# A change to a kernel

A Trainium2 kernel in Tile. Each change is traced through the code before it is run; then its result is given, and at the end why.

## The inputs

The reference program's inputs, by name, type and shape:

~~~text
x: float32 [16, 128, 512]
ctx_2048: float32 [16, 128, 512]
L0_xattn_Wq: float32 [128, 128]
L0_xattn_bq: float32 [128]
L0_xattn_Wk: float32 [128, 128]
L0_xattn_bk: float32 [128]
L0_xattn_Wv: float32 [128, 128]
L0_xattn_bv: float32 [128]
L0_xattn_Wo: float32 [128, 128]
L0_xattn_bo: float32 [128]
L0_ffn_gate_w: float32 [32, 512]
L0_ffn_w_gate_proj: float32 [32, 192, 512]
L0_ffn_w_up_proj: float32 [32, 192, 512]
L0_ffn_w_down_proj: float32 [32, 512, 192]
~~~

## The kernel

This version passes the check below.

~~~python
from contextlib import ExitStack
import numpy as np
import concourse.bass as bass
import concourse.tile as tile
from concourse import mybir
from concourse.masks import make_identity
from concourse._compat import with_exitstack
F32 = mybir.dt.float32
I32 = mybir.dt.int32
AF = mybir.ActivationFunctionType
ALU = mybir.AluOpType
AX = mybir.AxisListType
PSUM = bass.MemoryType.PSUM
P = 128
B, C, T = 16, 128, 512
HEADS, HD = 8, 16
NG, HPG = 2, 4
SLOT = 32
NT = T // P
E, I, TOPK = 32, 192, 8
IR = I - P
NK = T // P
GB = 4
NGRP = B // GB
CAP = 576
HALF = CAP // 2
NB = CAP // 32
NM = -(-CAP // P)
NSLOT = E * CAP
ZROWS = 9
FAR = float(1 << 20)
EPS = 1e-5
VW = HPG * (P + HD)
LOWEST = -3.0e38
@with_exitstack
def kernel_body(
    ctx: ExitStack,
    tc: tile.TileContext,
    x: bass.AP,
    c: bass.AP,
    wqk: bass.AP,
    bqk: bass.AP,
    wvo: bass.AP,
    bv: bass.AP,
    bo: bass.AP,
    rope: bass.AP,
    gate: bass.AP,
    route_c: bass.AP,
    wgu: bass.AP,
    wd: bass.AP,
    out: bass.AP,
):
    nc = tc.nc
    const = ctx.enter_context(tc.tile_pool(name="const", bufs=1))
    wpool = ctx.enter_context(tc.tile_pool(name="weights", bufs=3))
    dram = ctx.enter_context(tc.tile_pool(name="dram", bufs=1, space=bass.MemoryType.DRAM))
    xall = dram.tile([B * P, T], F32, tag="xall", name="xall")
    xslot = dram.tile([NSLOT, T], F32, tag="xslot", name="xslot")
    yslot = dram.tile([NSLOT, T], F32, tag="yslot", name="yslot")
    xs = [const.tile([P, T], F32, tag=f"x{b}", name=f"x{b}") for b in range(B)]
    slots = [const.tile([P, TOPK], I32, tag=f"slot{b}", name=f"slot{b}") for b in range(B)]
    w8 = [const.tile([P, TOPK], F32, tag=f"w8_{b}", name=f"w8_{b}") for b in range(B)]
    wover = const.tile([P, B, E], F32, tag="wover", name="wover")
    taken = [const.tile([P, E], F32, tag=f"taken{i}", name=f"taken{i}") for i in range(2)]
    nc.vector.memset(taken[0], 0.0)
    ident = const.tile([P, P], F32, tag="ident", name="ident")
    make_identity(nc, ident)
    eps = const.tile([P, 1], F32, tag="eps", name="eps")
    nc.vector.memset(eps, EPS)
    for b in range(GB):
        nc.sync.dma_start(xs[b], x[b])
    wqk_sb = const.tile([P, 2, 2, NG, P], F32, tag="wqk", name="wqk_sb")
    nc.sync.dma_start(wqk_sb, wqk)
    bqk_sb = const.tile([P, 2, 2, NG], F32, tag="bqk", name="bqk_sb")
    nc.sync.dma_start(bqk_sb, bqk)
    rope_sb = const.tile([P, 2, T], F32, tag="rope", name="rope_sb")
    nc.sync.dma_start(rope_sb, rope)
    wvo_sb = const.tile([P, 2, C], F32, tag="wvo", name="wvo_sb")
    nc.sync.dma_start(wvo_sb, wvo)
    bv_sb = const.tile([P, NT, C], F32, tag="bv", name="bv_sb")
    nc.sync.dma_start(bv_sb, bv)
    bo_sb = const.tile([P, 1], F32, tag="bo", name="bo_sb")
    nc.sync.dma_start(bo_sb, bo)
    gate_sb = const.tile([P, NK, E], F32, tag="gate", name="gate_sb")
    route_sb = const.tile([P, 2 * P + E], F32, tag="route", name="route_sb")
    def load_expert(e, name):
        wgu_sb = wpool.tile([P, NK, 2 * I], F32, tag="wgu", name=f"wgu{name}")
        wd_sb = wpool.tile([P, 2, T], F32, tag="wd", name=f"wd{name}")
        nc.sync.dma_start(wgu_sb, wgu[e])
        nc.sync.dma_start(wd_sb, wd[e])
        return wgu_sb, wd_sb
    with ExitStack() as actx:
        keep = actx.enter_context(tc.tile_pool(name="keep", bufs=1))
        io = actx.enter_context(tc.tile_pool(name="io", bufs=2))
        qk = actx.enter_context(tc.tile_pool(name="qk", bufs=2))
        pp = actx.enter_context(tc.tile_pool(name="pp", bufs=3))
        small = actx.enter_context(tc.tile_pool(name="small", bufs=4))
        ps_s = actx.enter_context(tc.tile_pool(name="ps_s", bufs=2, space=PSUM))
        ps_m = actx.enter_context(tc.tile_pool(name="ps_m", bufs=4, space=PSUM))
        vpads = []
        for i in range(2):
            vp = keep.tile([P, NT, NG, VW], F32, tag=f"vpad{i}", name=f"vpad{i}")
            nc.gpsimd.memset(vp, 0.0)
            for sc in range(NT):
                nc.gpsimd.memset(
                    vp[:, sc].rearrange("p g (j w) -> p g j w", w=P + HD)[:, :, :, 64 : 64 + HD], 1.0
                )
            vpads.append(vp)
        zeros = keep.tile([P, ZROWS * T], F32, tag="zeros", name="zeros")
        nc.gpsimd.memset(zeros, 0.0)
        for r in range(0, NSLOT, P * ZROWS):
            nc.scalar.dma_start(
                xslot[r : r + P * ZROWS, :].rearrange("(p r) t -> p (r t)", r=ZROWS), zeros
            )
        maxes = []
        for i in range(2):
            mc = keep.tile([P, NT, HPG, SLOT], F32, tag=f"maxes{i}", name=f"maxes{i}")
            nc.gpsimd.memset(mc, 0.0)
            maxes.append(mc)
        def norm_stats(grp, which):
            mv = small.tile([P, GB, 2], F32, tag=f"mv{which}", name=f"mv{which}_{grp}", bufs=2)
            for i in range(GB):
                st = small.tile([P, 6], F32, tag="bnst", name=f"st{which}_{grp}_{i}")
                nc.vector.bn_stats(st, xs[grp * GB + i])
                nc.vector.bn_aggr(mv[:, i, :], st)
            std = small.tile([P, GB], F32, tag="std", name=f"std{which}_{grp}", bufs=2)
            nc.scalar.activation(std, mv[:, :, 1], AF.Sqrt, bias=eps, scale=1.0)
            rstd = small.tile([P, GB], F32, tag=f"rstd{which}", name=f"rstd{which}_{grp}", bufs=2)
            nc.vector.reciprocal(rstd, std)
            return mv, rstd
        def normed(b, stats, which):
            mv, rstd = stats
            i = b % GB
            xn = io.tile([P, T], F32, tag="xn", name=f"xn{which}_{b}")
            nc.vector.tensor_scalar(
                xn, xs[b], mv[:, i, 0:1], rstd[:, i : i + 1], ALU.subtract, ALU.mult
            )
            return xn
        def values(b, cb):
            ps = ps_m.tile([P, T], F32, tag="m", name=f"psv_{b}")
            for sc in range(NT):
                nc.tensor.matmul(
                    ps[:, sc * C : (sc + 1) * C],
                    cb[:, sc * P : (sc + 1) * P],
                    wvo_sb[:, 0, :],
                    start=True,
                    stop=True,
                )
            v3 = ps.rearrange("p (s g j w) -> p s g j w", s=NT, g=NG, j=HPG)
            b3 = bv_sb.rearrange("p s (g j w) -> p s g j w", g=NG, j=HPG)
            for g in range(NG):
                nc.vector.tensor_tensor(
                    vpads[b % 2][:, :, g, :].rearrange("p s (j w) -> p s j w", w=P + HD)[:, :, :, 0:HD],
                    v3[:, :, g],
                    b3[:, :, g],
                    ALU.add,
                )
        def project(b, g, side, src):
            parts = []
            for var in range(2):
                ps = ps_m.tile([P, T], F32, tag="m", name=f"psp_{b}_{g}_{side}_{var}")
                nc.tensor.matmul(ps, wqk_sb[:, side, var, g, :], src, start=True, stop=True)
                t = qk.tile([P, T], F32, tag=f"part{var}", name=f"part_{b}_{g}_{side}_{var}")
                nc.vector.scalar_tensor_tensor(
                    t, ps, bqk_sb[:, side, var, g : g + 1], rope_sb[:, var, :], ALU.add, ALU.mult
                )
                parts.append(t)
            r = qk.tile([P, T], F32, tag=f"qk{side}", name=f"qk_{b}_{g}_{side}")
            nc.gpsimd.tensor_tensor(r, parts[0], parts[1], ALU.add)
            return r
        def unit_maxes(b, g, q, k):
            mc = maxes[g]
            for tt in range(NT):
                for jp in range(HPG // 2):
                    s = ps_s.tile([P, 2, T], F32, tag="s", name=f"s1_{b}_{g}_{tt}_{jp}")
                    for i in range(2):
                        rows = slice((2 * jp + i) * SLOT, (2 * jp + i + 1) * SLOT)
                        nc.tensor.matmul(
                            s[:, i, :], q[rows, tt * P : (tt + 1) * P], k[rows, :], start=True, stop=True
                        )
                    nc.vector.tensor_reduce(mc[:, tt, 2 * jp : 2 * jp + 2, HD], s, AX.X, ALU.max)
                    yield
            ps = ps_m.tile([P, T], F32, tag="m", name=f"psmx_{b}_{g}")
            for tt in range(NT):
                nc.tensor.transpose(
                    ps[:, tt * P : (tt + 1) * P], mc[:, tt].rearrange("p j w -> p (j w)"), ident
                )
            qa = qk.tile([P, T], F32, tag="qa", name=f"qa_{b}_{g}")
            nc.vector.tensor_tensor(qa, q, ps, ALU.subtract)
            return qa
        def unit_attend(b, g, qa, k, oT):
            av = ps_m.tile([P, T], F32, tag="m", name=f"av_{b}_{g}")
            pend = None
            def weigh(sc, jp, pr):
                for i in range(2):
                    j = 2 * jp + i
                    nc.tensor.matmul(
                        av,
                        vpads[b % 2][:, sc, g, j * P : (j + 1) * P],
                        pr[:, i, :],
                        start=(sc == 0 and jp == 1 and i == 0),
                        stop=(sc == NT - 1 and jp == 0 and i == 1),
                    )
            for sc in range(NT):
                for jp in reversed(range(HPG // 2)):
                    s = ps_s.tile([P, 2, T], F32, tag="s", name=f"s2_{b}_{g}_{sc}_{jp}")
                    for i in range(2):
                        rows = slice((2 * jp + i) * SLOT, (2 * jp + i + 1) * SLOT)
                        nc.tensor.matmul(
                            s[:, i, :], k[rows, sc * P : (sc + 1) * P], qa[rows, :], start=True, stop=True
                        )
                    pr = pp.tile([P, 2, T], F32, tag="p", name=f"p_{b}_{g}_{sc}_{jp}")
                    nc.scalar.activation(pr, s, AF.Exp, scale=HD**-0.5)
                    if pend is not None:
                        weigh(*pend)
                    pend = (sc, jp, pr)
                    yield
            weigh(*pend)
            r = io.tile([64, T], F32, tag="rden", name=f"rden_{b}_{g}")
            nc.vector.reciprocal(r, av[64:128, :])
            nc.vector.tensor_tensor(oT[g * 64 : (g + 1) * 64, :], av[0:64, :], r, ALU.mult)
        def project_out(b, oT):
            ps = ps_m.tile([P, T], F32, tag="m", name=f"pso_{b}")
            nc.tensor.matmul(ps, wvo_sb[:, 1, :], oT, start=True, stop=True)
            nc.vector.scalar_tensor_tensor(xs[b], ps, bo_sb[:, 0:1], xs[b], ALU.add, ALU.add)
        def route(b, stats):
            xn = normed(b, stats, 2)
            nc.sync.dma_start(xall[b * P : (b + 1) * P, :], xn)
            ps = ps_m.tile([P, T], F32, tag="m", name=f"pst_{b}")
            for kk in range(NK):
                nc.tensor.transpose(
                    ps[:, kk * P : (kk + 1) * P], xn[:, kk * P : (kk + 1) * P], ident
                )
            xt = io.tile([P, NK, P], F32, tag="xt", name=f"xt_{b}")
            nc.scalar.copy(xt, ps.rearrange("p (k t) -> p k t", k=NK))
            pl = ps_m.tile([P, T], F32, tag="m", name=f"psl_{b}")
            for kk in range(NK):
                nc.tensor.matmul(
                    pl[:, 0:E], xt[:, kk, :], gate_sb[:, kk, :], start=(kk == 0), stop=(kk == NK - 1)
                )
            lg = small.tile([P, E], F32, tag="lg", name=f"lg_{b}")
            nc.vector.tensor_copy(lg, pl[:, 0:E])
            top = small.tile([P, TOPK], F32, tag="top", name=f"top_{b}")
            nc.vector.max(top, lg)
            rest = small.tile([P, E], F32, tag="rest", name=f"rest_{b}")
            nc.vector.match_replace(rest, top, lg, LOWEST)
            chosen = small.tile([P, E], F32, tag="chosen", name=f"chosen_{b}")
            nc.vector.tensor_tensor(chosen, lg, rest, ALU.not_equal)
            pr = ps_m.tile([P, T], F32, tag="m", name=f"psr_{b}")
            nc.tensor.matmul(pr[:, 0:E], route_sb[:, 0:P], chosen, start=True, stop=False)
            nc.tensor.matmul(pr[:, 0:E], route_sb[:, P : 2 * P], taken[b % 2], start=False, stop=True)
            nc.vector.tensor_tensor(taken[(b + 1) % 2], taken[b % 2], chosen, ALU.add)
            fits = small.tile([P, E], F32, tag="fits", name=f"fits_{b}")
            nc.vector.scalar_tensor_tensor(fits, pr[:, 0:E], float(CAP), chosen, ALU.is_lt, ALU.mult)
            key = small.tile([P, E], F32, tag="key", name=f"key_{b}")
            nc.vector.tensor_tensor(key, pr[:, 0:E], route_sb[:, 2 * P : 2 * P + E], ALU.add)
            nc.vector.tensor_tensor(key, key, fits, ALU.mult)
            key8 = small.tile([P, TOPK], F32, tag="key8", name=f"key8_{b}")
            nc.vector.max(key8, key)
            far = small.tile([P, TOPK], F32, tag="far", name=f"far_{b}")
            nc.vector.tensor_scalar(far, key8, 0.0, FAR, ALU.is_equal, ALU.mult)
            nc.vector.scalar_tensor_tensor(slots[b], key8, -1.0, far, ALU.add, ALU.add)
            for k in range(TOPK):
                put = nc.gpsimd.indirect_dma_start(
                    out=xslot,
                    out_offset=bass.IndirectOffsetOnAxis(ap=slots[b][:, k : k + 1], axis=0),
                    in_=xn,
                    in_offset=None,
                    bounds_check=NSLOT - 1,
                    oob_is_err=False,
                )
                tc.declare_no_dep(put.ins, group="puts", reason="no slot is given twice")
                tc.add_to_no_dep_group("puts", put.ins)
            ntop = small.tile([P, 1], F32, tag="ntop", name=f"ntop_{b}")
            nc.vector.tensor_scalar_mul(ntop, top[:, 0:1], -1.0)
            ex = small.tile([P, E], F32, tag="ex", name=f"ex_{b}")
            nc.scalar.activation(ex, lg, AF.Exp, bias=ntop, scale=1.0)
            num = small.tile([P, E], F32, tag="num", name=f"num_{b}")
            nc.vector.tensor_tensor(num, ex, chosen, ALU.mult)
            den = small.tile([P, 1], F32, tag="den", name=f"den_{b}")
            nc.vector.tensor_reduce(den, num, AX.X, ALU.add)
            rden = small.tile([P, 1], F32, tag="rd", name=f"rd_{b}")
            nc.vector.reciprocal(rden, den)
            w = small.tile([P, E], F32, tag="w", name=f"w_{b}")
            nc.vector.tensor_scalar_mul(w, num, rden)
            wf = small.tile([P, E], F32, tag="wf", name=f"wf_{b}")
            nc.vector.tensor_tensor(wf, w, fits, ALU.mult)
            nc.vector.tensor_tensor(wover[:, b, :], w, wf, ALU.subtract)
            same = small.tile([P, TOPK, E], F32, tag="same", name=f"same_{b}", bufs=2)
            nc.vector.tensor_tensor(
                same,
                key.unsqueeze(1).to_broadcast([P, TOPK, E]),
                key8.unsqueeze(2).to_broadcast([P, TOPK, E]),
                ALU.is_equal,
            )
            nc.vector.tensor_tensor(same, same, wf.unsqueeze(1).to_broadcast([P, TOPK, E]), ALU.mult)
            nc.vector.tensor_reduce(w8[b], same, AX.X, ALU.add)
        stats1 = norm_stats(0, 1)
        pend = None
        oTs = {}
        def finish(unit):
            b, g, qa, k = unit
            if g == 0:
                oTs[b] = io.tile([P, T], F32, tag="oT", name=f"oT_{b}")
            yield from unit_attend(b, g, qa, k, oTs[b])
            if g == NG - 1:
                project_out(b, oTs.pop(b))
                if b % GB == GB - 1:
                    grp = b // GB
                    stats2 = norm_stats(grp, 2)
                    for bb in range(grp * GB, (grp + 1) * GB):
                        route(bb, stats2)
        for b in range(B):
            if b == 0:
                nc.sync.dma_start(gate_sb, gate)
                nc.sync.dma_start(route_sb, route_c)
            cb = io.tile([P, T], F32, tag="ctx", name=f"ctx_{b}", bufs=3)
            nc.sync.dma_start(cb, c[b])
            if b + GB < B:
                nc.sync.dma_start(xs[b + GB], x[b + GB])
            if b == GB - 1:
                ready = [load_expert(e, e) for e in range(3)]
            if b % GB == 0 and b:
                stats1 = norm_stats(b // GB, 1)
            xn = normed(b, stats1, 1)
            values(b, cb)
            for g in range(NG):
                q = project(b, g, 0, xn)
                k = project(b, g, 1, cb)
                last = finish(pend) if pend is not None else iter(())
                ahead = unit_maxes(b, g, q, k)
                while True:
                    try:
                        next(ahead)
                    except StopIteration as done:
                        pend = (b, g, done.value, k)
                        break
                    next(last, None)
                for _ in last:
                    pass
        for _ in finish(pend):
            pass
    xp = ctx.enter_context(tc.tile_pool(name="xp", bufs=2))
    hp = ctx.enter_context(tc.tile_pool(name="h", bufs=2))
    sp = ctx.enter_context(tc.tile_pool(name="silu", bufs=3))
    gp = ctx.enter_context(tc.tile_pool(name="gather", bufs=8))
    ps_u = ctx.enter_context(tc.tile_pool(name="ps_u", bufs=2, space=PSUM))
    ps_o = ctx.enter_context(tc.tile_pool(name="ps_o", bufs=2, space=PSUM))
    pf = ps_o.tile([P, T], F32, tag="y", name="ps_count")
    nc.tensor.matmul(pf[:, 0:E], route_sb[:, P : 2 * P], taken[B % 2], start=True, stop=True)
    most = const.tile([P, 1], F32, tag="most", name="most")
    nc.vector.tensor_reduce(most, pf[:, 0:E], AX.X, ALU.max)
    over = const.tile([P, 1], I32, tag="over", name="over")
    nc.vector.tensor_scalar(over, most, float(CAP), None, ALU.is_gt)
    def turned(rows, n, name):
        xg = xp.tile([P, CAP // 32, P], F32, tag="xg", name=f"xg{name}")
        xt = xp.tile([P, NK, CAP], F32, tag="xt", name=f"xt{name}")
        for a in range(4):
            nc.sync.dma_start(
                xg[32 * a : 32 * (a + 1), 0 : n // 32, :],
                rows[:, a * P : (a + 1) * P].rearrange("(b j) q -> j b q", j=32),
            )
        nc.vector.transpose(
            xt[:, :, 0:n].rearrange("p c (b j) -> p b c j", j=32),
            xg[:, 0 : n // 32, :].rearrange("p b (c i) -> p b c i", i=32),
        )
        return xt
    def expert(w, xt, n, name, emit):
        wgu_sb, wd_sb = w
        half = n // 2
        h1 = hp.tile([P, CAP], F32, tag="h1", name=f"h1_{name}")
        h2 = hp.tile([P, CAP], F32, tag="h2", name=f"h2_{name}")
        for hf in range(2):
            cols = slice(hf * half, (hf + 1) * half)
            ps = []
            for ch in range(3):
                p = ps_u.tile([P, T], F32, tag=f"u{ch}", name=f"psu_{name}_{hf}_{ch}")
                for kk in range(NK):
                    nc.tensor.matmul(
                        p[:, 0:half],
                        wgu_sb[:, kk, ch * P : (ch + 1) * P],
                        xt[:, kk, cols],
                        start=(kk == 0),
                        stop=(kk == NK - 1),
                    )
                ps.append(p)
            s1 = sp.tile([P, HALF], F32, tag="s1", name=f"s1_{name}_{hf}")
            nc.scalar.activation(s1[:, 0:half], ps[0][:, 0:half], AF.Silu)
            nc.vector.tensor_tensor(h1[:, cols], ps[1][:, 0:half], s1[:, 0:half], ALU.mult)
            s2 = sp.tile([P, HALF], F32, tag="s2", name=f"s2_{name}_{hf}")
            nc.scalar.activation(s2[IR:P, 0:half], ps[2][0:IR, 0:half], AF.Silu)
            lo = hf * half
            while lo < (hf + 1) * half:
                hi = min((lo // P + 1) * P, (hf + 1) * half)
                to = IR * (lo // P % 2)
                at = slice(lo - hf * half, hi - hf * half)
                nc.vector.tensor_tensor(
                    h2[to : to + IR, lo:hi], ps[2][IR:P, at], s2[IR:P, at], ALU.mult
                )
                lo = hi
        for m0 in range(0, -(-n // P), 2):
            ys = []
            for m in range(m0, min(m0 + 2, -(-n // P))):
                k = min(P, n - m * P)
                y = ps_o.tile([P, T], F32, tag="y", name=f"psy_{name}_{m}")
                nc.tensor.matmul(
                    y[0:k, :], h1[:, m * P : m * P + k], wd_sb[:, 0, :], start=True, stop=False
                )
                ys.append((m, k, y))
            for m, k, y in ys:
                to = IR * (m % 2)
                nc.tensor.matmul(
                    y[0:k, :],
                    h2[to : to + IR, m * P : m * P + k],
                    wd_sb[to : to + IR, 1, :],
                    start=False,
                    stop=True,
                )
            for m, k, y in ys:
                emit(m, k, y)
    for e in range(E):
        w = ready[e] if e < 3 else load_expert(e, e)
        xt = turned(xslot[e * CAP : (e + 1) * CAP, :], CAP, f"_{e}")
        yb = hp.tile([P, NM, T], F32, tag="yb", name=f"yb_{e}")
        def keep_rows(m, k, y):
            if m % 2:
                nc.vector.tensor_copy(yb[0:k, m, :], y[0:k, :])
            else:
                nc.scalar.copy(yb[0:k, m, :], y[0:k, :])
        expert(w, xt, CAP, f"{e}", keep_rows)
        full = CAP // P
        to = yslot[e * CAP : e * CAP + full * P, :].rearrange("(m p) t -> p m t", p=P)
        nc.sync.dma_start(to, yb[:, 0:full, :])
        if CAP % P:
            nc.sync.dma_start(
                yslot[e * CAP + full * P : (e + 1) * CAP, :], yb[0 : CAP % P, full, :]
            )
        if e >= E - TOPK:
            k = E - 1 - e
            for b in range(B):
                g = gp.tile([P, T], F32, tag="g", name=f"g_{k}_{b}")
                if k == TOPK - 1 and b < 8:
                    nc.gpsimd.memset(g, 0.0)
                nc.gpsimd.indirect_dma_start(
                    out=g,
                    out_offset=None,
                    in_=yslot[0 : (e + 1) * CAP, :],
                    in_offset=bass.IndirectOffsetOnAxis(ap=slots[b][:, k : k + 1], axis=0),
                    bounds_check=(e + 1) * CAP - 1,
                    oob_is_err=False,
                )
                nc.vector.scalar_tensor_tensor(
                    xs[b], g, w8[b][:, k : k + 1], xs[b], ALU.mult, ALU.add
                )
                if k == 0:
                    nc.sync.dma_start(out[b], xs[b])
    flag = nc.values_load(over[0:1, 0:1], min_val=0, max_val=1)
    with tc.If(flag > 0):
        with tc.For_i(0, E, 1) as e:
            w = load_expert(e, "_over")
            for grp in range(NGRP):
                n = GB * P
                xt = turned(xall[grp * n : (grp + 1) * n, :], n, f"_over{grp}")
                def add_rows(m, k, y):
                    b = grp * GB + m
                    nc.vector.scalar_tensor_tensor(
                        xs[b], y, wover[:, b, bass.ds(e, 1)], xs[b], ALU.mult, ALU.add
                    )
                expert(w, xt, n, f"over{grp}", add_rows)
        for b in range(B):
            nc.sync.dma_start(out[b], xs[b])
def _slots(w):
    w = np.asarray(w)
    heads = w.reshape((NG, HPG, HD) + w.shape[1:])
    swapped = np.concatenate([heads[:, :, HD // 2 :], heads[:, :, : HD // 2]], axis=2)
    r = np.zeros((2, NG, HPG, SLOT) + w.shape[1:], w.dtype)
    r[0, :, :, :HD] = heads
    r[1, :, :, :HD] = swapped
    return r.reshape((2, NG, P) + w.shape[1:])
def _rope():
    f32 = np.float32
    inv = f32(1.0) / np.power(f32(10000.0), np.arange(0, HD, 2, dtype=f32) / f32(HD))
    f = np.arange(T, dtype=f32)[None, :] * inv.astype(f32)[:, None]
    r = np.zeros((HPG, SLOT, 2, T), f32)
    half = HD // 2
    r[:, :half, 0] = r[:, half:HD, 0] = np.cos(f)
    r[:, :half, 1] = -np.sin(f)
    r[:, half:HD, 1] = np.sin(f)
    r[:, HD, 0] = 1.0
    return r.reshape(P, 2, T)
def kernel(**inputs):
    import concourse.bacc as _bacc
    from concourse.bass_utils import run_bass_kernel_spmd as _run
    a = {k: np.asarray(v) for k, v in inputs.items()}
    wqk = np.stack([_slots(a["L0_xattn_Wq"]), _slots(a["L0_xattn_Wk"])])
    bqk = np.stack([_slots(a["L0_xattn_bq"]), _slots(a["L0_xattn_bk"])])
    bqk.reshape(2, 2, NG, HPG, SLOT)[1, 0, :, :, HD] = 1.0
    gate, up = (
        a[f"L0_ffn_w_{n}_proj"].transpose(0, 2, 1).reshape(E, 4, NK, 32, I).transpose(0, 1, 3, 2, 4)
        for n in ("gate", "up")
    )
    wgu = np.concatenate([gate[..., :P], up[..., :P], gate[..., P:], up[..., P:]], axis=-1)
    wd = a["L0_ffn_w_down_proj"].transpose(0, 2, 1)
    route = np.concatenate(
        [
            np.triu(np.ones((P, P), np.float32), 1),
            np.ones((P, P), np.float32),
            np.broadcast_to(np.arange(E, dtype=np.float32) * CAP + 1, (P, E)),
        ],
        axis=1,
    )
    arrays = {
        "x": a["x"],
        "c": a["ctx_2048"],
        "wqk": wqk.transpose(4, 0, 1, 2, 3),
        "bqk": bqk.transpose(3, 0, 1, 2),
        "wvo": np.stack([a["L0_xattn_Wv"], a["L0_xattn_Wo"]]).transpose(2, 0, 1),
        "bv": np.broadcast_to(a["L0_xattn_bv"], (P, NT, C)),
        "bo": a["L0_xattn_bo"].reshape(C, 1),
        "rope": _rope(),
        "gate": a["L0_ffn_gate_w"].reshape(E, NK, P).transpose(2, 1, 0),
        "route": route,
        "wgu": wgu.reshape(E, P, NK, 2 * I),
        "wd": np.stack([wd[:, :P], np.concatenate([wd[:, P:], wd[:, P:]], axis=1)], axis=2),
    }
    nc = _bacc.Bacc("TRN2", target_bir_lowering=False, num_devices=1)
    sent, args = {}, []
    for name, v in arrays.items():
        sent[f"in_{name}_dram"] = v = np.ascontiguousarray(v)
        args.append(
            nc.dram_tensor(f"in_{name}_dram", v.shape, mybir.dt.from_np(v.dtype), kind="ExternalInput").ap()
        )
    args.append(nc.dram_tensor("out_dram", (B, C, T), F32, kind="ExternalOutput").ap())
    with tile.TileContext(nc) as tc:
        kernel_body(tc, *args)
    r = _run(nc, [sent], core_ids=[0])
    return r.results[0]["out_dram"]
~~~

## The check

Each version is built for the chip and then run in the instruction-level simulator with its race detector on. The run must end, and the outputs must be finite and agree with the reference within bounds. A version can fail by a data race, a semaphore race, a deadlock, NaN or inf, wrong values, a read of memory that it has not written, or a refusal by the build. The simulator fills memory that was never written with NaN and refuses most reads of bytes that still belong to an earlier tile. Tile gives a tile its slot at its first write; tiles of one tag take their slots in the order in which the code first writes them, while other ready work may be reordered; a deadlock over slots is found when the kernel is built.

## Change 1, to the kernel above

~~~diff
--- before.py
+++ after.py
@@ -28,7 +28,10 @@
 NM = -(-CAP // P)
 NSLOT = E * CAP
 ZROWS = 9
+ROW = 560
+WCOL, NCOL = T, T + E
 FAR = float(1 << 20)
+NOUT = B * P + CAP
 EPS = 1e-5
 VW = HPG * (P + HD)
 LOWEST = -3.0e38
@@ -46,6 +49,7 @@
     rope: bass.AP,
     gate: bass.AP,
     route_c: bass.AP,
+    number: bass.AP,
     wgu: bass.AP,
     wd: bass.AP,
     out: bass.AP,
@@ -55,11 +59,8 @@
     wpool = ctx.enter_context(tc.tile_pool(name="weights", bufs=3))
     dram = ctx.enter_context(tc.tile_pool(name="dram", bufs=1, space=bass.MemoryType.DRAM))
     xall = dram.tile([B * P, T], F32, tag="xall", name="xall")
-    xslot = dram.tile([NSLOT, T], F32, tag="xslot", name="xslot")
-    yslot = dram.tile([NSLOT, T], F32, tag="yslot", name="yslot")
+    xslot = dram.tile([NSLOT, ROW], F32, tag="xslot", name="xslot")
     xs = [const.tile([P, T], F32, tag=f"x{b}", name=f"x{b}") for b in range(B)]
-    slots = [const.tile([P, TOPK], I32, tag=f"slot{b}", name=f"slot{b}") for b in range(B)]
-    w8 = [const.tile([P, TOPK], F32, tag=f"w8_{b}", name=f"w8_{b}") for b in range(B)]
     wover = const.tile([P, B, E], F32, tag="wover", name="wover")
     taken = [const.tile([P, E], F32, tag=f"taken{i}", name=f"taken{i}") for i in range(2)]
     nc.vector.memset(taken[0], 0.0)
@@ -83,6 +84,7 @@
     nc.sync.dma_start(bo_sb, bo)
     gate_sb = const.tile([P, NK, E], F32, tag="gate", name="gate_sb")
     route_sb = const.tile([P, 2 * P + E], F32, tag="route", name="route_sb")
+    number_sb = const.tile([P, B + ZROWS], F32, tag="number", name="number_sb")
     def load_expert(e, name):
         wgu_sb = wpool.tile([P, NK, 2 * I], F32, tag="wgu", name=f"wgu{name}")
         wd_sb = wpool.tile([P, 2, T], F32, tag="wd", name=f"wd{name}")
@@ -106,12 +108,14 @@
                     vp[:, sc].rearrange("p g (j w) -> p g j w", w=P + HD)[:, :, :, 64 : 64 + HD], 1.0
                 )
             vpads.append(vp)
-        zeros = keep.tile([P, ZROWS * T], F32, tag="zeros", name="zeros")
-        nc.gpsimd.memset(zeros, 0.0)
-        for r in range(0, NSLOT, P * ZROWS):
-            nc.scalar.dma_start(
-                xslot[r : r + P * ZROWS, :].rearrange("(p r) t -> p (r t)", r=ZROWS), zeros
-            )
+        empty = keep.tile([P, ZROWS, ROW], F32, tag="empty", name="empty")
+        nc.gpsimd.memset(empty, 0.0)
+        def clear(part):
+            for r in range(part * 2 * P * ZROWS, (part + 1) * 2 * P * ZROWS, P * ZROWS):
+                nc.scalar.dma_start(
+                    xslot[r : r + P * ZROWS, :].rearrange("(p r) t -> p (r t)", r=ZROWS),
+                    empty.rearrange("p r t -> p (r t)"),
+                )
         maxes = []
         for i in range(2):
             mc = keep.tile([P, NT, HPG, SLOT], F32, tag=f"maxes{i}", name=f"maxes{i}")
@@ -131,9 +135,12 @@
         def normed(b, stats, which):
             mv, rstd = stats
             i = b % GB
-            xn = io.tile([P, T], F32, tag="xn", name=f"xn{which}_{b}")
+            if which == 2:
+                xn = io.tile([P, ROW], F32, tag="row", name=f"row_{b}", bufs=GB)
+            else:
+                xn = io.tile([P, T], F32, tag="xn", name=f"xn{which}_{b}")
             nc.vector.tensor_scalar(
-                xn, xs[b], mv[:, i, 0:1], rstd[:, i : i + 1], ALU.subtract, ALU.mult
+                xn[:, 0:T], xs[b], mv[:, i, 0:1], rstd[:, i : i + 1], ALU.subtract, ALU.mult
             )
             return xn
         def values(b, cb):
@@ -223,9 +230,10 @@
             ps = ps_m.tile([P, T], F32, tag="m", name=f"pso_{b}")
             nc.tensor.matmul(ps, wvo_sb[:, 1, :], oT, start=True, stop=True)
             nc.vector.scalar_tensor_tensor(xs[b], ps, bo_sb[:, 0:1], xs[b], ALU.add, ALU.add)
+            nc.sync.dma_start(out[b * P : (b + 1) * P, :], xs[b])
         def route(b, stats):
             xn = normed(b, stats, 2)
-            nc.sync.dma_start(xall[b * P : (b + 1) * P, :], xn)
+            nc.sync.dma_start(xall[b * P : (b + 1) * P, :], xn[:, 0:T])
             ps = ps_m.tile([P, T], F32, tag="m", name=f"pst_{b}")
             for kk in range(NK):
                 nc.tensor.transpose(
@@ -259,18 +267,8 @@
             nc.vector.max(key8, key)
             far = small.tile([P, TOPK], F32, tag="far", name=f"far_{b}")
             nc.vector.tensor_scalar(far, key8, 0.0, FAR, ALU.is_equal, ALU.mult)
-            nc.vector.scalar_tensor_tensor(slots[b], key8, -1.0, far, ALU.add, ALU.add)
-            for k in range(TOPK):
-                put = nc.gpsimd.indirect_dma_start(
-                    out=xslot,
-                    out_offset=bass.IndirectOffsetOnAxis(ap=slots[b][:, k : k + 1], axis=0),
-                    in_=xn,
-                    in_offset=None,
-                    bounds_check=NSLOT - 1,
-                    oob_is_err=False,
-                )
-                tc.declare_no_dep(put.ins, group="puts", reason="no slot is given twice")
-                tc.add_to_no_dep_group("puts", put.ins)
+            slot = small.tile([P, TOPK], I32, tag="slot", name=f"slot_{b}")
+            nc.vector.scalar_tensor_tensor(slot, key8, -1.0, far, ALU.add, ALU.add)
             ntop = small.tile([P, 1], F32, tag="ntop", name=f"ntop_{b}")
             nc.vector.tensor_scalar_mul(ntop, top[:, 0:1], -1.0)
             ex = small.tile([P, E], F32, tag="ex", name=f"ex_{b}")
@@ -281,20 +279,25 @@
             nc.vector.tensor_reduce(den, num, AX.X, ALU.add)
             rden = small.tile([P, 1], F32, tag="rd", name=f"rd_{b}")
             nc.vector.reciprocal(rden, den)
-            w = small.tile([P, E], F32, tag="w", name=f"w_{b}")
+            w = xn[:, WCOL : WCOL + E]
             nc.vector.tensor_scalar_mul(w, num, rden)
+            nc.vector.tensor_copy(
+                xn[:, NCOL:ROW], number_sb[:, b : b + 1].to_broadcast([P, ROW - NCOL])
+            )
+            for k in range(TOPK):
+                put = nc.gpsimd.indirect_dma_start(
+                    out=xslot,
+                    out_offset=bass.IndirectOffsetOnAxis(ap=slot[:, k : k + 1], axis=0),
+                    in_=xn,
+                    in_offset=None,
+                    bounds_check=NSLOT - 1,
+                    oob_is_err=False,
+                )
+                tc.declare_no_dep(put.ins, group="puts", reason="no slot is given twice")
+                tc.add_to_no_dep_group("puts", put.ins)
             wf = small.tile([P, E], F32, tag="wf", name=f"wf_{b}")
             nc.vector.tensor_tensor(wf, w, fits, ALU.mult)
             nc.vector.tensor_tensor(wover[:, b, :], w, wf, ALU.subtract)
-            same = small.tile([P, TOPK, E], F32, tag="same", name=f"same_{b}", bufs=2)
-            nc.vector.tensor_tensor(
-                same,
-                key.unsqueeze(1).to_broadcast([P, TOPK, E]),
-                key8.unsqueeze(2).to_broadcast([P, TOPK, E]),
-                ALU.is_equal,
-            )
-            nc.vector.tensor_tensor(same, same, wf.unsqueeze(1).to_broadcast([P, TOPK, E]), ALU.mult)
-            nc.vector.tensor_reduce(w8[b], same, AX.X, ALU.add)
         stats1 = norm_stats(0, 1)
         pend = None
         oTs = {}
@@ -314,10 +317,15 @@
             if b == 0:
                 nc.sync.dma_start(gate_sb, gate)
                 nc.sync.dma_start(route_sb, route_c)
+                nc.sync.dma_start(number_sb, number)
+                nc.vector.tensor_copy(empty[:, :, NCOL], number_sb[:, B : B + ZROWS])
             cb = io.tile([P, T], F32, tag="ctx", name=f"ctx_{b}", bufs=3)
             nc.sync.dma_start(cb, c[b])
             if b + GB < B:
                 nc.sync.dma_start(xs[b + GB], x[b + GB])
+            if b == 1:
+                for part in range(8):
+                    clear(part)
             if b == GB - 1:
                 ready = [load_expert(e, e) for e in range(3)]
             if b % GB == 0 and b:
@@ -343,9 +351,8 @@
     xp = ctx.enter_context(tc.tile_pool(name="xp", bufs=2))
     hp = ctx.enter_context(tc.tile_pool(name="h", bufs=2))
     sp = ctx.enter_context(tc.tile_pool(name="silu", bufs=3))
-    gp = ctx.enter_context(tc.tile_pool(name="gather", bufs=8))
-    ps_u = ctx.enter_context(tc.tile_pool(name="ps_u", bufs=2, space=PSUM))
-    ps_o = ctx.enter_context(tc.tile_pool(name="ps_o", bufs=2, space=PSUM))
+    ps_u = ctx.enter_context(tc.tile_pool(name="ps_u", bufs=4, space=PSUM))
+    ps_o = ctx.enter_context(tc.tile_pool(name="ps_o", bufs=4, space=PSUM))
     pf = ps_o.tile([P, T], F32, tag="y", name="ps_count")
     nc.tensor.matmul(pf[:, 0:E], route_sb[:, P : 2 * P], taken[B % 2], start=True, stop=True)
     most = const.tile([P, 1], F32, tag="most", name="most")
@@ -365,8 +372,21 @@
             xg[:, 0 : n // 32, :].rearrange("p b (c i) -> p b c i", i=32),
         )
         return xt
-    def expert(w, xt, n, name, emit):
-        wgu_sb, wd_sb = w
+    def slot_notes(e):
+        full = CAP // P
+        notes = xp.tile([P, NM, E + 1], F32, tag="notes", name=f"notes_{e}")
+        rows = xslot[e * CAP : (e + 1) * CAP, WCOL : NCOL + 1]
+        nc.sync.dma_start(
+            notes[:, 0:full, :], rows[0 : full * P, :].rearrange("(m p) w -> p m w", p=P)
+        )
+        rest = CAP - full * P
+        nc.sync.dma_start(notes[0:rest, full, :], rows[full * P :, :])
+        to = xp.tile([P, NM], I32, tag="to", name=f"to_{e}")
+        nc.vector.tensor_copy(to[:, 0:full], notes[:, 0:full, E])
+        nc.vector.tensor_copy(to[0:rest, full : full + 1], notes[0:rest, full, E : E + 1])
+        return notes, to
+    def up(w, xt, n, name):
+        wgu_sb = w[0]
         half = n // 2
         h1 = hp.tile([P, CAP], F32, tag="h1", name=f"h1_{name}")
         h2 = hp.tile([P, CAP], F32, tag="h2", name=f"h2_{name}")
@@ -374,7 +394,7 @@
             cols = slice(hf * half, (hf + 1) * half)
             ps = []
             for ch in range(3):
-                p = ps_u.tile([P, T], F32, tag=f"u{ch}", name=f"psu_{name}_{hf}_{ch}")
+                p = ps_u.tile([P, T], F32, tag="u", name=f"psu_{name}_{hf}_{ch}")
                 for kk in range(NK):
                     nc.tensor.matmul(
                         p[:, 0:half],
@@ -398,6 +418,10 @@
                     h2[to : to + IR, lo:hi], ps[2][IR:P, at], s2[IR:P, at], ALU.mult
                 )
                 lo = hi
+        return h1, h2
+    def down(w, h, n, name, emit):
+        wd_sb = w[1]
+        h1, h2 = h
         for m0 in range(0, -(-n // P), 2):
             ys = []
             for m in range(m0, min(m0 + 2, -(-n // P))):
@@ -418,44 +442,42 @@
                 )
             for m, k, y in ys:
                 emit(m, k, y)
+    def settle(e, w, h, notes, to):
+        yb = hp.tile([P, NM, T], F32, tag="yb", name=f"yb_{e}")
+        def weighted(m, k, y):
+            if m % 2:
+                nc.vector.tensor_scalar_mul(yb[0:k, m, :], y[0:k, :], notes[0:k, m, e : e + 1])
+            else:
+                nc.scalar.activation(
+                    yb[0:k, m, :], y[0:k, :], AF.Copy, scale=notes[0:k, m, e : e + 1]
+                )
+            add = nc.gpsimd.indirect_dma_start(
+                out=out,
+                out_offset=bass.IndirectOffsetOnAxis(ap=to[0:k, m : m + 1], axis=0),
+                in_=yb[0:k, m, :],
+                in_offset=None,
+                compute_op=ALU.add,
+            )
+            tc.declare_no_dep(add.ins, group=f"adds{e}", reason="no row is in two slots of an expert")
+            tc.add_to_no_dep_group(f"adds{e}", add.ins)
+        down(w, h, CAP, f"{e}", weighted)
+    pend = None
+    ahead = turned(xslot[0:CAP, 0:T], CAP, "_0"), slot_notes(0)
     for e in range(E):
         w = ready[e] if e < 3 else load_expert(e, e)
-        xt = turned(xslot[e * CAP : (e + 1) * CAP, :], CAP, f"_{e}")
-        yb = hp.tile([P, NM, T], F32, tag="yb", name=f"yb_{e}")
-        def keep_rows(m, k, y):
-            if m % 2:
-                nc.vector.tensor_copy(yb[0:k, m, :], y[0:k, :])
-            else:
-                nc.scalar.copy(yb[0:k, m, :], y[0:k, :])
-        expert(w, xt, CAP, f"{e}", keep_rows)
-        full = CAP // P
-        to = yslot[e * CAP : e * CAP + full * P, :].rearrange("(m p) t -> p m t", p=P)
-        nc.sync.dma_start(to, yb[:, 0:full, :])
-        if CAP % P:
-            nc.sync.dma_start(
-                yslot[e * CAP + full * P : (e + 1) * CAP, :], yb[0 : CAP % P, full, :]
-            )
-        if e >= E - TOPK:
-            k = E - 1 - e
-            for b in range(B):
-                g = gp.tile([P, T], F32, tag="g", name=f"g_{k}_{b}")
-                if k == TOPK - 1 and b < 8:
-                    nc.gpsimd.memset(g, 0.0)
-                nc.gpsimd.indirect_dma_start(
-                    out=g,
-                    out_offset=None,
-                    in_=yslot[0 : (e + 1) * CAP, :],
-                    in_offset=bass.IndirectOffsetOnAxis(ap=slots[b][:, k : k + 1], axis=0),
-                    bounds_check=(e + 1) * CAP - 1,
-                    oob_is_err=False,
-                )
-                nc.vector.scalar_tensor_tensor(
-                    xs[b], g, w8[b][:, k : k + 1], xs[b], ALU.mult, ALU.add
-                )
-                if k == 0:
-                    nc.sync.dma_start(out[b], xs[b])
+        xt, notes = ahead
+        if e + 1 < E:
+            rows = xslot[(e + 1) * CAP : (e + 2) * CAP, 0:T]
+            ahead = turned(rows, CAP, f"_{e + 1}"), slot_notes(e + 1)
+        h = up(w, xt, CAP, f"{e}")
+        if pend is not None:
+            settle(*pend)
+        pend = (e, w, h, *notes)
+    settle(*pend)
     flag = nc.values_load(over[0:1, 0:1], min_val=0, max_val=1)
     with tc.If(flag > 0):
+        for b in range(B):
+            nc.vector.memset(xs[b], 0.0)
         with tc.For_i(0, E, 1) as e:
             w = load_expert(e, "_over")
             for grp in range(NGRP):
@@ -466,9 +488,9 @@
                     nc.vector.scalar_tensor_tensor(
                         xs[b], y, wover[:, b, bass.ds(e, 1)], xs[b], ALU.mult, ALU.add
                     )
-                expert(w, xt, n, f"over{grp}", add_rows)
+                down(w, up(w, xt, n, f"over{grp}"), n, f"over{grp}", add_rows)
         for b in range(B):
-            nc.sync.dma_start(out[b], xs[b])
+            nc.gpsimd.dma_start(out[b * P : (b + 1) * P, :], xs[b], accum_op=ALU.add)
 def _slots(w):
     w = np.asarray(w)
     heads = w.reshape((NG, HPG, HD) + w.shape[1:])
@@ -509,6 +531,13 @@
         ],
         axis=1,
     )
+    number = np.concatenate(
+        [
+            np.arange(B * P).reshape(B, P).T,
+            B * P + np.arange(P * ZROWS).reshape(P, ZROWS) % CAP,
+        ],
+        axis=1,
+    ).astype(np.float32)
     arrays = {
         "x": a["x"],
         "c": a["ctx_2048"],
@@ -520,6 +549,7 @@
         "rope": _rope(),
         "gate": a["L0_ffn_gate_w"].reshape(E, NK, P).transpose(2, 1, 0),
         "route": route,
+        "number": number,
         "wgu": wgu.reshape(E, P, NK, 2 * I),
         "wd": np.stack([wd[:, :P], np.concatenate([wd[:, P:], wd[:, P:]], axis=1)], axis=2),
     }
@@ -530,8 +560,8 @@
         args.append(
             nc.dram_tensor(f"in_{name}_dram", v.shape, mybir.dt.from_np(v.dtype), kind="ExternalInput").ap()
         )
-    args.append(nc.dram_tensor("out_dram", (B, C, T), F32, kind="ExternalOutput").ap())
+    args.append(nc.dram_tensor("out_dram", (NOUT, T), F32, kind="ExternalOutput").ap())
     with tile.TileContext(nc) as tc:
         kernel_body(tc, *args)
     r = _run(nc, [sent], core_ids=[0])
-    return r.results[0]["out_dram"]
+    return r.results[0]["out_dram"][: B * P].reshape(B, C, T)
~~~

### Trace

1. Hunks in order.
- Constants: `ROW = 560`, `WCOL, NCOL = T, T + E` = 512, 544; `NOUT` = 2048 + 576 = 2624.
- New argument `number`, and tile `number_sb` [128, 25].
- `xslot` rows become 560 wide; `yslot`, `slots` and `w8` go.
- `zeros` becomes `empty` [128, 9, 560]; the clearing moves into `clear(part)`, called at b == 1.
- `normed(…, 2)` uses tag `row`, 4 slots.
- `project_out` also stores to `out`.
- `route`: `slot` from `small`; weights and number go into `xn`; the puts move later; `same` goes.
- Expert phase: PSUM tags become `u` (4) and `y` (4); `expert` is split into `up`/`down`; `slot_notes` and `settle` are new; results accumulate into `out` by indirect DMA.
- Overflow branch: `xs` is zeroed and stored with `accum_op`.
- Host: `number` array, larger output, slice on return.

2. Clearing. Each part covers 2 × 1152 rows, and 8 parts give 18432 = `NSLOT`. Each DMA source is 9 × 560 = 5040 elements per partition, matching `"(p r) t -> p (r t)"`. Who writes `empty`? The GpSimd memset fills all of it, and at b = 0 `empty[:, :, NCOL]` takes `number_sb[:, B : B + ZROWS]`, both [128, 9]. `number_sb` is loaded two lines before. `clear` comes at b = 1, after both writes. Partition p, row r holds 2048 + (9p + r) % 576. As 1152 = 2 × 576, slot s of any expert reads 2048 + s, so the numbers are distinct within an expert.

3. Routed rows. Columns 0:512 come from `tensor_scalar`, 512:544 from `tensor_scalar_mul(w, num, rden)`, and 544:560 from the broadcast copy of `number_sb[:, b : b + 1]`. All 560 are written before the puts read `xn`. Token p of batch b gets b·128 + p; for b = 15, p = 127 that is 2047. Puts follow the clears in code, and only puts sit in group "puts", so the clear-to-put dependency remains. `slot` is read by 8 puts; its slot is freed only after them. Four `row` tiles serve one group; the fifth waits for batch 0's puts, which need nothing from it.

4. SBUF during attention, in bytes per partition padded to 32. Const: xs 32768, wover 2048, taken 256, ident 512, wqk 4096, bqk 32, rope 4096, wvo 1024, bv 2048, gate 512, route 1152, number 128, four small ones 128, giving 48800. Weights 3 × 10240 = 30720. Keep: 36864 + 20160 + 4096 = 61120. Io: xn, rden, oT and xt 16384, ctx 6144, row 8960, giving 31488. Qk 20480; pp 12288. Small: eight E-wide tags 4096, four 8-wide 512, rest about 832, giving 5440. The sum is 210336 against 208 KiB = 212992, so 2656 bytes remain. The Trainium skill's SBUF page gives that limit as approximate, so space closes but narrowly.

5. PSUM. 4 + 4 banks are exactly 8. In `up`, half 0 takes three `u` slots; half 1 takes the fourth and then waits for `psu_0_0_0`, whose Silu needs nothing from half 1. `down` holds two `y` at a time, and `ps_count` is read early by `most`. No cycle.

6. Expert pipeline, trip e = 1: `notes_2` is created while `notes_0` still awaits `settle(0)`, and `notes_1` is live; that is three uses on two slots. Is it a deadlock? `notes_2` and `to_2` get slots only at first write, so those writes are held until `settle(0)` ends. `settle(0)` needs h of expert 0, w 0, `y` and `yb`; none depends on `notes_2`. Ready work may pass the held writes, and `up(1)` uses `xt_1`, already loaded. Trip 16 repeats this with 17 and 15. On the last trip no new notes are made, and `settle(*pend)` runs expert 31. For h, experts e and e+1 fill two slots; for weights, e and e+1 lie within three. `xt_2` takes `xt_0`'s slot after `up(0)`. It closes as a stall, not a cycle.

7. Notes contents. `rows` covers columns 512..544, 33 wide; the first DMA fills m = 0..3, the second 64 rows of m = 4. `to` is written on the same ranges, and readers use `[0:k, …]` with k = 64 at m = 4. Column `e` is the token's softmax weight for expert e, and a token occupies the slot only if it fits. The int32 numbers are small and exact in fp32. Unpacking `(e, w, h, *notes)` yields notes and to. The operands are a [P, 1] scalar on VectorE, and an ACTIVATE scale pointer with a PSUM input and SBUF output, which the ScalarE page allows.

8. Accumulating DMAs. The DMA page warns of lost additions between overlapping accumulates, and of repeated indices inside one. Within expert e, tokens are distinct and empty slots are distinct, so the five exempt adds touch disjoint rows. Expert e+1 uses group `adds{e+1}`, so it keeps its order after `adds{e}`. The base stores in `project_out` precede every add in code and overlap `out`, so that dependency stands. Issue is from GpSimd, as accumulation requires.

9. Who first writes rows 2048..2623 of `out`? Only the adds. There are at most 2048 × 8 = 16384 puts into 18432 slots, so at least 2048 empty slots always add there. Their rows are zero, so y = 0 and the scale is 0; the addend is 0, but the destination is read before any kernel store. If the output buffer starts as NaN, those rows stay NaN. The value returned is `r.results[0]["out_dram"][: B * P]`, so they never enter the compared result, and nothing in the kernel loads them. How the runner initialises an output buffer is not printed, nor whether the accumulate's own read of it is refused. It remains an open risk, not an established fault.

10. Overflow branch. The main sum is already in `out`. `xs` is zeroed, then gathers only `wover` terms, and the DMA adds it over all 2048 rows. `xs`'s earlier stores are tracked readers. The `up`/`down` call uses n = 512, half = 256, which fits `HALF` = 288. Closed.

11. Weighing. Indices, slots, ordering and arithmetic all close. The riskiest new access is the accumulate into the spare rows of `out`, closed for the result by `[: B * P]` but exposed if that read itself is policed, as NaN or as unwritten memory. The narrow SBUF margin comes second. The forecast is a pass, with real doubt on the spare rows.

Verdict before the run: it passes the check (chance of passing: 62 in 100).

### Result

The version passed the check.

## Why change 1 passed

A near version read memory that it had not written, or went out of bounds:

~~~text
RuntimeError: Attempt to read data for sbuf tensor row_0_1324 (id: 217) accessed memory that's partially uninitialized
~~~

From that version to this one:

~~~diff
--- before.py
+++ after.py
@@ -282,5 +282,7 @@
             w = xn[:, WCOL : WCOL + E]
             nc.vector.tensor_scalar_mul(w, num, rden)
-            nc.vector.tensor_copy(xn[:, NCOL : NCOL + 1], number_sb[:, b : b + 1])
+            nc.vector.tensor_copy(
+                xn[:, NCOL:ROW], number_sb[:, b : b + 1].to_broadcast([P, ROW - NCOL])
+            )
             for k in range(TOPK):
                 put = nc.gpsimd.indirect_dma_start(
~~~

The deciding rule comes from the check and the message: every byte of an SBUF tile that a DMA sends must have been written. Each put has `in_=xn`, so it reads all 560 columns of a `row` tile. Three writers cover them: `xn[:, 0:T]` gives 0 to 511, `w = xn[:, WCOL : WCOL + E]` gives 512 to 543, and the copy into `xn[:, NCOL:ROW]` gives 544 to 559.

The near version copied the token number into `NCOL : NCOL + 1` alone. Columns 545 to 559, 15 per partition, had no writer, and the message names `row_0_1324` as "partially uninitialized". It does not name the reader; the puts are the likely one, since the `xall` store takes `xn[:, 0:T]` and the other uses of `xn` stay inside written columns. Broadcasting the number over `ROW - NCOL` = 16 columns fills the tail.

Those columns are padding: later loads from `xslot` take `0:T` or `WCOL : NCOL + 1`. By the code, stale padding would not change the result on a chip (not run). In the old kernel the put's source was a 512-wide tile written whole.

The trace in hindsight. The forecast was right. Step 3 decided it: it splits the row into 0:512, 512:544 and 544:560 and finds all 560 written before the puts, which is just what the near version lacked. Step 11 nevertheless ranked the spare rows of `out` as the riskiest access, not the row's tail. One detail is false, without effect: step 2 says that `number_sb` is loaded two lines before, but its load is the line directly before the copy into `empty`. The other steps hold. The sum of 210336 bytes in step 4 recounts correctly, and the build accepted the space. The doubt of step 9, the accumulate's read of rows 2048 to 2623, rested on the runner's unprinted initial contents; the pass shows that the checker does not refuse it. Step 6's reading of a stall without a cycle agrees with a build that found no deadlock.

To carry over. When a tile is widened to a padded row and a DMA sends the whole row, add up the column ranges of its writers against the full width, padding included, before the first send.
